# A change to a kernel

A Trainium2 kernel in raw Bass. Each change is traced through the code before it is run; then its result is given, and at the end why.

## The inputs

From the reference program:

~~~python
kernel_name = 'mk_flamingo_gated_d1_seqx_r4_4389c5'
~~~

The reference program's inputs, by name, type and shape:

~~~text
x: float32 [8, 256, 256]
ctx_1024: float32 [8, 256, 256]
mask_BxS2_bf1: bool [8, 256]
mask_BxSxS2_bf1: bool [8, 256, 256]
g_xattn: float32 [1]
g_ffn: float32 [1]
L0_xattn_Wq: float32 [256, 256]
L0_xattn_Wk: float32 [256, 256]
L0_xattn_Wv: float32 [256, 256]
L0_xattn_Wo: float32 [256, 256]
L0_xattn_bo: float32 [256]
L0_ffn_clip_x: float32 [1]
L0_ffn_clip_down: float32 [1]
L0_ffn_w_gate: float32 [704, 256]
L0_ffn_w_up: float32 [704, 256]
L0_ffn_w_down: float32 [256, 704]
~~~

## The kernel

This version passes the check below. Parts that the changes do not touch are left out, as marked.

~~~python
from contextlib import ExitStack
import concourse.bass as bass
from concourse import mybir
P = 128
ALU = mybir.AluOpType
ACT = mybir.ActivationFunctionType
AX = mybir.AxisListType
F32 = mybir.dt.float32
BF16 = mybir.dt.bfloat16
U8 = mybir.dt.uint8
RMAX = bass.bass_isa.ReduceOp.max
RADD = bass.bass_isa.ReduceOp.add
MAGIC = 12582912.0
# ... lines 14 to 16 left out
class Chain:
    def __init__(self, engine, sem):
        self.engine, self.sem, self.base, self.n = engine, sem, 0, 0
    def then(self, instruction):
        instruction.then_inc(self.sem, 1)
        self.n += 1
        return self.base + self.n
    def wait(self):
        self.engine.wait_ge(self.sem, self.base + self.n)
    def step(self, instruction):
        self.then(instruction)
        self.wait()
    def loop(self, i, per_iteration):
        self.before = self.base + self.n
        self.per = per_iteration
        self.base, self.n = self.before + i * per_iteration, 0
    def end(self, iterations):
        assert self.n == self.per, (self.n, self.per)
        self.base, self.n = self.before + iterations * self.per, 0
def flamingo_block(nc, x, ctx_in, mask_rows, mask_full, g_xattn, g_ffn, Wq, Wk, Wv, Wo, bo,
                   clip_x, clip_down, w_gate, w_up, w_down, out):
    B, S, E = x.shape
    I = w_gate.shape[0]
    H = 16
    D = E // H
    EC = E // P
    QC = S // P
    NT = B * QC
    T = B * S
    IC = -(-I // P)
# ... lines 47 to 54 left out
    NCH = 4
    CW = T // NCH
    CT = CW // P
    SCALE = float(D) ** -0.5
    assert E == 2 * P and S == 2 * P and D == 16 and CW == 512 and UNITS == 8
    scratch = nc.dram_tensor("qk_parts", (B, 2, 3, E, S), BF16).ap()
# ... lines 61 to 63 left out
    with ExitStack() as stack:
# ... lines 65 to 70 left out
        x_rows = sb("x_rows", [P, NT, E])
        w_t = sb("w_t", [P, 4, EC, E])
        v_all = sb("v_all", [P, NT, E])
        v_cur = sb("v_cur", [P, 2, QC, H, 2 * D])
        mask_u8 = sb("mask_u8", [P, NT, S], U8)
        mask_bias = sb("mask_bias", [P, NT, S], BF16)
        wgu_rows = sb("wgu_rows", [P, 2, IC, E])
        wd_rows = sb("wd_rows", [P, EC, I])
        wgu_b = sb("wgu_b", [P, 2, IC, E], BF16)
        wd_b = sb("wd_b", [P, EC, I], BF16)
        wgu_t = sb("wgu_t", [P, 2, EC, IC * P], BF16)
        wd_t = sb("wd_t", [P, IC, E], BF16)
# ... lines 83 to 85 left out
        tg_bo = sb("tg_bo", [P, E])
        wd_scale = sb("wd_scale", [P, E])
        wd_diag = sb("wd_diag", [P, EC, P])
        neg_max = sb("neg_max", [P, 2, QC, H])
        max_f = sb("max_f", [HH, 2, S])
        max_parts = sb("max_parts", [HH, 2, 2, S], BF16)
# ... lines 92 to 99 left out
        mv2 = sb("mv2", [P, NT, 2])
        rs2 = sb("rs2", [P, NT])
# ... lines 102 to 104 left out
        mask_all = sb("mask_all", [P, 1])
        full_rows = sb("full_rows", [P, 1], mybir.dt.int32)
        pad_u8 = sb("pad_u8", [NT, P], U8)
        pad_f = sb("pad_f", [NT, P])
        magic = sb("magic", [P, 1])
        minus_masked = sb("minus_masked", [P, 1])
        poison = sb("poison", [P, NT])
        gate_x = sb("gate_x", [P, NT])
        w_amax = sb("w_amax", [P, 2 * IC + EC])
        w_scale = sb("w_scale", [P, 2 * IC + EC])
        w_inv = sb("w_inv", [P, 2 * IC + EC])
        w_scale_x = sb("w_scale_x", [P, 2 * IC])
        h_max = sb("h_max", [P, NCH * IC])
        x_shift = sb("x_shift", [P, NT])
        big = sb("big", [P, IC * T])
        words = 2 * H * S // 2
        q_st = big[:, 0:words].bitcast(BF16).rearrange("p (a h s) -> p a h s", a=2, h=H)
        k_st = big[:, words:2 * words].bitcast(BF16).rearrange("p (a h s) -> p a h s", a=2, h=H)
        ctx_rows = big[:, 2 * words:2 * words + 2 * QC * E].rearrange("p (a c e) -> p a c e", a=2, c=QC)
        p_buf = big[:, 2 * words:2 * words + 4 * 2 * QC * S].rearrange("p (n a c s) -> p n a c s", n=4, a=2, c=QC)
        h_all = big[:, :].rearrange("p (c t) -> p c t", c=IC)
        arena = sb("arena", [P, 8192])
        used = [0]
        def part(size, first=False):
            used[0] = size if first else used[0] + size
            assert used[0] <= 8192
            return arena[:, used[0] - size:used[0]]
        w_rows = part(4 * EC * E, True).rearrange("p (w c e) -> p w c e", w=4, c=EC)
        xn = part(2 * QC * E).rearrange("p (a c e) -> p a c e", a=2, c=QC)
        xn_t = part(2 * EC * S).rearrange("p (a n) -> p a n", a=2)
        ctx_t = part(2 * EC * S).rearrange("p (a n) -> p a n", a=2)
        parts = part(2 * 2 * 3 * EC * S // 2).bitcast(BF16).rearrange("p (a w k n) -> p a w k n", a=2, w=2, k=3)
        resid = sb("resid", [P, 2, 2, EC * S])
        o_t = part(2 * S, True).rearrange("p (a s) -> p a s", a=2)
# ... lines 139 to 150 stand in the diff
        bank_o = pb("bank_o", [P, 512])
        bank_m = pb("bank_m", [P, 512])
        spare = (bank_o, bank_m)
        x_in = [sem(f"x_in{p}") for p in range(2)]
        c_in = [sem(f"c_in{p}") for p in range(2)]
        w_in = [sem(f"w_in{w}") for w in range(4)]
        ffn_w_in, mask_in, small_in = sem("ffn_w_in"), sem("mask_in"), sem("small_in")
        parts_out = [sem(f"parts_out{p}") for p in range(2)]
        stack_in = [[sem(f"stack_in{p}{h}") for h in range(2)] for p in range(2)]
        max_in = [sem(f"max_in{h}") for h in range(2)]
        stored = sem("stored")
        idents, consts, ones_rows = sem("idents"), sem("consts"), sem("ones_rows")
        w_tr, w_ready = sem("w_tr"), sem("w_ready")
        tanhs, tg_ready, sig_ready = sem("tanhs"), sem("tg_ready"), sem("sig_ready")
        mask_ready, pad_ready = sem("mask_ready"), sem("pad_ready")
        gate_ready, carrier = sem("gate_ready"), sem("carrier")
        all_ready, full_counted, full_ready = sem("all_ready"), sem("full_counted"), sem("full_ready")
        stats_done, rstd_done, xn_ready = sem("stats_done"), sem("rstd_done"), sem("xn_ready")
        xt_done, ct_done = sem("xt_done"), sem("ct_done")
        xn_t_ready, ctx_t_ready = sem("xn_t_ready"), sem("ctx_t_ready")
        q_done, k_done, v_done = sem("q_done"), sem("k_done"), sem("v_done")
        hi_done, mid_done, lo_done = sem("hi_done"), sem("mid_done"), sem("lo_done")
        res_done = sem("res_done")
        v_stored = sem("v_stored")
        w_scaled, w_rounded, w_whole = sem("w_scaled"), sem("w_rounded"), sem("w_whole")
        wq_tr, wq_ready = sem("wq_tr"), sem("wq_ready")
        diag_ready, diag_done, wd_scale_ready = sem("diag_ready"), sem("diag_done"), sem("wd_scale_ready")
        a_done, max_done = sem("a_done"), sem("max_done")
        mt_done, mf_done, mp_done = sem("mt_done"), sem("mf_done"), sem("mp_done")
        s_done, exp_done = sem("s_done"), sem("exp_done")
        v_ready = sem("v_ready")
        pv_done, ot_done = sem("pv_done"), sem("ot_done")
        ot_tr, nrm_done = sem("ot_tr"), sem("nrm_done")
        at_tr, at_done = sem("at_tr"), sem("at_done")
# ... lines 185 to 188 left out
        poison_sum, x_over_scale = sem("poison_sum"), sem("x_over_scale")
        xq_ready, xq_tr, xq_t_ready = sem("xq_ready"), sem("xq_tr"), sem("xq_t_ready")
        gate_done, up_done, silu_done, h_done = sem("gate_done"), sem("up_done"), sem("silu_done"), sem("h_done")
        pad_zero, h_scale_ready = sem("pad_zero"), sem("h_scale_ready")
        y_rounded, y_free, hq_ready = sem("y_rounded"), sem("y_free"), sem("hq_ready")
        down_done, y_scaled, out_ready = sem("down_done"), sem("y_scaled"), sem("out_ready")
        dve_chain, pool_chain = sem("dve_chain"), sem("pool_chain")
        G, CLIP, TG, EXPC, SIG = (scal[:, n:n + 2] for n in (0, 2, 4, 6, 8))
        AMAX, S_X, INV_X, HMAX, S_H, INV_H, OUT_S, PSUM_, PALL, TMP, TMP2 = (scal[:, n:n + 1] for n in range(10, 21))
        block = stack.enter_context(nc.Block())
        def tiles(b):
            return slice(QC * b, QC * b + QC) if isinstance(b, int) else bass.ds(b * QC, QC)
        def tile(t):
            return slice(t, t + 1) if isinstance(t, int) else bass.ds(t, 1)
        def alone(engine):
            engine.sem_inc(carrier, 1)
        def pairs(engine, first, last, step):
            with engine.Fori(0, (last - first + 1) // 2) as i:
# ... lines 207 to 209 left out
        def _(sp):
            def w_load(n, w):
                sp.dma_start(w_rows[:, n], w.rearrange("(c p) e -> p c e", p=P)).then_inc(w_in[n], 16)
            def x_load(b):
                if b >= 2:
                    sp.wait_ge(x_in[b % 2], 16 * (b // 2))
                sp.dma_start(x_rows[:, tiles(b)], x_dram[:, tiles(b)]).then_inc(x_in[b % 2], 16)
# ... lines 217 to 234 left out
            def stack_load(b, p, half):
                h = slice(HH * half, HH * half + HH)
# ... lines 237 to 263 left out
            def step(b, p, i=None, ahead=True, after=True):
                max_rows(b, p, 1)
                if after:
                    sp.wait_ge(s_done, UNITS * b + UNITS // 2)
                    stack_load(b + 2, p, 0)
                if ahead:
                    max_rows(b + 1, 1 - p, 0)
                if after:
                    sp.wait_ge(s_done, UNITS * b + UNITS)
                    stack_load(b + 2, p, 1)
# ... lines 274 to 277 left out
            step(7, 1, ahead=False, after=False)
            with sp.Fori(0, B) as b:
                sp.wait_ge(out_ready, b + 1)
                sp.dma_start(out_dram[:, tiles(b)], x_rows[:, tiles(b)]).then_inc(stored, 16)
            sp.wait_ge(stored, 16 * B)
        @block.gpsimd
        def _(pool):
# ... lines 285 to 295 left out
            def rstd(y, var, v, t, out):
                alone(pool)
                chain.step(pool.tensor_scalar(v, var, EPS, None, ALU.add))
                chain.step(pool.tensor_tensor(y, v, minus_half[:], ALU.pow))
                chain.step(pool.tensor_tensor(t, v, y, ALU.mult))
                chain.step(pool.tensor_tensor(v, t, y, ALU.mult))
                alone(pool)
                chain.step(pool.tensor_scalar(t, v, -0.5, 1.5, ALU.mult, ALU.add))
                alone(pool)
                return pool.tensor_tensor(out, y, t, ALU.mult)
# ... lines 306 to 308 left out
            def lo_parts(b, p):
                for w in range(2):
                    pool.wait_ge(mid_done, 2 * b + w + 1)
                    pool.tensor_tensor(parts[:, p, w, LO[w]], resid[:, p, w], parts[:, p, w, MID[w]],
                                       ALU.subtract).then_inc(lo_done, 1)
# ... lines 314 to 322 left out
            with pool.Fori(0, 2) as i:
# ... lines 324 to 326 left out
            chain.end(2)
# ... lines 328 to 331 left out
            def max_split(b, half):
# ... lines 333 to 335 left out
                pool.tensor_tensor(max_parts[:, half, 1], max_f[:, half], max_parts[:, half, 0],
                                   ALU.subtract).then_inc(mp_done, 1)
            def second_rstd(b):
                pool.wait_ge(row_done, b + 1)
                rstd(newton[:, 2], mv2_now[:, :, 1], newton[:, 0], newton[:, 1], rs2[:, tiles(b)]).then_inc(rs2_ready, 1)
            def step(b, p, i=None, first=False, ahead=True):
                if not first:
                    pool.wait_ge(max_in[1], 32 * b)
                max_split(b, 1)
                pool.tensor_tensor(x_rows[:, tiles(b)], x_rows[:, tiles(b)],
                                   tg_bo[:].unsqueeze(1).to_broadcast([P, QC, E]), ALU.add
                                   ).then_inc(x_res_ready, 1)
                if ahead:
                    if not first:
                        pool.wait_ge(pv_done, GROUPS * b)
                    v_copy(b + 1, 1 - p)
                    pool.wait_ge(max_in[0], 32 * (b + 1))
                    max_split(b + 1, 0)
                if not first:
                    second_rstd(b - 1)
# ... lines 356 to 362 left out
            pool.wait_ge(v_stored, B + 1)
# ... lines 364 to 367 left out
            with pool.Fori(0, 3) as i:
# ... lines 369 to 371 left out
            chain.end(3)
            step(7, 1, ahead=False)
# ... lines 374 to 377 left out
            pool.memset(h_all[ILAST:P, IC - 1], 0.0).then_inc(pad_zero, 1)
# ... lines 379 to 381 left out
            with pool.Fori(0, B) as b:
                pool.wait_ge(y_scaled, b + 5)
                pool.tensor_tensor(x_rows[:, tiles(b)], x_rows[:, tiles(b)], v_all[:, tiles(b)], ALU.add
                                   ).then_inc(out_ready, 1)
        @block.scalar
        def _(act):
# ... lines 388 to 400 left out
            act.activation(EXPC, CLIP, ACT.Exp, scale=-1.0).then_inc(tanhs, 1)
# ... lines 402 to 414 left out
            def project(b, p, j, ahead=True):
# ... lines 416 to 420 left out
                for w in range(2):
                    act.wait_ge(res_done, 2 * b + w + 3)
                    act.activation(parts[:, p, w, MID[w]], resid[:, p, w], ACT.Copy).then_inc(mid_done, 1)
                    if w == 0:
                        act.wait_ge(v_done, b + 1)
                        act.activation(v_all[:, tiles(b)], bank_o[:].rearrange("p (c e) -> p c e", c=QC), ACT.Copy
                                       ).then_inc(v_stored, 1)
                if ahead:
# ... lines 429 to 436 left out
            act.activation(mask_bias[:], mask_u8[:], ACT.Identity, scale=MASKED, bias=minus_masked[:]
                           ).then_inc(mask_ready, 1)
            def max_copy(b, half, start=False):
# ... lines 440 to 442 left out
                act.activation(max_f[:, half], bank_m[0:HH, 0:S], ACT.Copy).then_inc(mf_done, 1)
# ... lines 444 to 446 left out
            def round_weights(first, last):
                for rows, n, r in weight_pieces[first:last]:
                    act.activation(rows, rows, ACT.Identity, scale=w_inv[0:r, n:n + 1], bias=magic[0:r]
# ... lines 450 to 459 left out
            project(6, 0, 3, ahead=False)
            round_weights(10, 14)
            project(7, 1, 3, ahead=False)
            def exp(b, u, start):
# ... lines 464 to 466 left out
                act.activation(p_buf[:, u % 4], bank_b[:, 2 * (u % 2):2 * (u % 2) + 2].rearrange(
                    "p a (c s) -> p a c s", c=QC), ACT.Exp, scale=SCALE).then_inc(exp_done, 1)
            def ot_copy(b, g, start=False):
# ... lines 470 to 472 left out
                act.activation(o_t[:, g % 2], bank_o[:, 0:S], ACT.Copy).then_inc(ot_done, 1)
# ... lines 474 to 477 left out
            def ffn_weights(n):
# ... lines 479 to 484 left out
                                   bank[:, 0:2 * EC * P].rearrange("p (k f) -> p k f", k=EC)[:, :, 0:w],
                                   ACT.Copy).then_inc(wq_ready, 1)
                elif n < 9:
                    c = 2 * (n - 6)
                    w = 2 if n < 8 else 1
                    act.activation(wd_t[:, c:c + w], bank[:, 0:w * E].rearrange("p (c e) -> p c e", c=w),
                                   ACT.Copy).then_inc(wq_ready, 1)
                else:
                    act.activation(wd_t[0:ILAST, IC - 1], bank[0:ILAST, 0:E], ACT.Copy).then_inc(wq_ready, 1)
            def step(b, p, i=None, first=False, ahead=True):
                for u in range(UNITS):
                    exp(b, u, first)
                    if u == 0:
                        if not first:
                            ot_copy(b - 1, 3)
                        max_copy(b, 1, first)
                    if u == 2:
                        ot_copy(b, 0, first)
                        if not first:
                            att_copy(b - 1)
                    if u == 4:
                        ot_copy(b, 1, first)
                        if ahead:
                            max_copy(b + 1, 0)
                    if u == 6:
                        ot_copy(b, 2)
                    if not ahead and u >= 4:
                        ffn_weights(2 * (u - 4))
                        ffn_weights(2 * (u - 4) + 1)
            step(0, 0, first=True)
            pairs(act, 1, 6, step)
            step(7, 1, ahead=False)
            ot_copy(7, 3)
            ffn_weights(8)
# ... lines 519 to 535 stand in the diff
                    act.wait_ge(gate_done, u + 1)
# ... lines 537 to 558 stand in the diff
            chain = Chain(dve, dve_chain)
            dve.memset(v_cur[:, :, :, :, D:2 * D], 1.0).then_inc(consts, 1)
# ... lines 561 to 567 stand in the diff
                alone(dve)
                for c in range(QC):
                    chain.then(dve.bn_stats(stats1[:, p, c], x_rows[:, tile(b * QC + c)]))
                chain.wait()
                alone(dve)
                for c in range(QC):
                    done = dve.bn_aggr(mv1[:, p, c], stats1[:, p, c])
                done.then_inc(stats_done, 1)
            def normalise(b, p):
                dve.wait_ge(rstd_done, b + 1)
                for c in range(QC):
                    done = dve.tensor_scalar(xn[:, p, c], x_rows[:, tile(b * QC + c)].squeeze(1),
                                             mv1[:, p, c, 0:1], rs1[:, p, c:c + 1], ALU.subtract, ALU.mult)
                done.then_inc(xn_ready, 1)
            def ctx_copy(b, p):
                dve.wait_ge(ct_done, b + 1)
                dve.tensor_copy(ctx_t[:, p], bank_b[:, 2 + p]).then_inc(ctx_t_ready, 1)
            def maxima(b, p, h, bank):
                dve.wait_ge(a_done, H * b + h + 1)
                dve.tensor_reduce(neg_max[:, p, :, h], bank.rearrange("p (c s) -> p c s", c=QC),
                                  axis=AX.X, op=ALU.max, negate=True).then_inc(max_done, 1)
            def project(b, p, j, xs=True, st=True, heads=None):
                if xs:
                    normalise(b + 2, p)
                if st:
                    stats(b + 3, 1 - p, j + 1 + p)
                for w in range(2):
                    dve.wait_ge(hi_done, 2 * b + w + 1)
                    dve.tensor_tensor(resid[:, p, w], bank_a[:, w], parts[:, p, w, HI[w]], ALU.subtract
                                      ).then_inc(res_done, 1)
                    if heads:
                        maxima(0, 0, heads[w], bank_m[:])
                if heads:
                    maxima(0, 0, heads[2], bank_m[:])
# ... lines 602 to 605 left out
            def mask_sums(n):
                t = bass.ds(n * (NT // 4), NT // 4)
                chain.then(dve.tensor_reduce(mask_sum[:, t], mask_u8[:, t], axis=AX.X, op=ALU.add))
            def weight_amax(g):
                chain.then(dve.tensor_reduce(w_amax[:, bass.ds(g * IC, IC - 1)], wgu_rows[:, tile(g), 0:IC - 1].squeeze(1),
                                             axis=AX.X, op=ALU.max, apply_absolute_value=True))
                chain.then(dve.tensor_reduce(w_amax[0:ILAST, bass.ds(g * IC + (IC - 1), 1)],
                                             wgu_rows[0:ILAST, tile(g), IC - 1].squeeze(1),
                                             axis=AX.X, op=ALU.max, apply_absolute_value=True))
            chain.step(dve.memset(w_amax[:], 1.0))
            chain.then(dve.memset(h_max[:], 0.0))
# ... lines 617 to 626 left out
            with dve.Fori(0, 2) as i:
# ... lines 628 to 633 left out
            chain.end(2)
            chain.wait()
# ... lines 636 to 638 left out
            chain.step(dve.tensor_scalar(w_scale[:], w_amax[:], 1.0 / QMAX, None, ALU.mult))
            dve.reciprocal(w_inv[:], w_scale[:]).then_inc(w_scaled, 1)
            project(5, 1, 2, st=False, heads=range(4, 8))
            dve.wait_ge(tanhs, 2)
            dve.tensor_scalar(tg_bo[:], tg_bo[:], TG[:, 0:1], None, ALU.mult).then_inc(tg_ready, 1)
            chain.step(dve.tensor_scalar(EXPC, EXPC, 1.0, None, ALU.add))
            chain.then(dve.reciprocal(SIG, EXPC))
# ... lines 646 to 648 left out
            chain.step(dve.tensor_scalar(poison[:], poison[:], 0.0, None, ALU.mult))
            dve.tensor_reduce(PSUM_, poison[:], axis=AX.X, op=ALU.add).then_inc(poison_sum, 1)
            dve.tensor_scalar(gate_x[:], poison[:], TG[:, 0:1], None, ALU.add).then_inc(gate_ready, 1)
# ... lines 652 to 655 left out
            def reciprocals(b, g):
                dve.wait_ge(ot_tr, GROUPS * b + g + 1)
                chain.then(dve.reciprocal(rec[:, g % 2], rows[:, :, :, D]))
            def divide(b, p, g):
                chain.wait()
                dve.tensor_tensor(att[:, p, :, 4 * D * g:4 * D * (g + 1)].rearrange("p c (h d) -> p c h d", h=4),
                                  rows[:, :, :, 0:D],
                                  rec[:, g % 2].unsqueeze(3).to_broadcast([P, QC, 4, D]), ALU.mult
                                  ).then_inc(nrm_done, 1)
            def residual(b):
                dve.wait_ge(x_res_ready, b + 1)
                dve.wait_ge(wo_done, b + 1)
                for c in range(QC):
                    t = tile(b * QC + c)
                    done = dve.scalar_tensor_tensor(x_rows[:, t].squeeze(1), bank_m[:, c * E:(c + 1) * E],
                                                    gate_x[:, t], x_rows[:, t].squeeze(1), ALU.mult, ALU.add)
                done.then_inc(x2_done, 1)
            def row_stats(b, c):
                dve.wait_ge(x2_done, b + 1)
                alone(dve)
                chain.then(dve.bn_stats(stats2[:, c], x_rows[:, tile(b * QC + c)]))
            def row_means(b):
                chain.wait()
                dve.wait_ge(rs2_ready, b + 1)
                alone(dve)
                for c in range(QC):
                    chain.then(dve.bn_aggr(mv2_now[:, c], stats2[:, c]))
            def centre(b):
                chain.wait()
                chain.then(dve.tensor_copy(mv2[:, tiles(b)], mv2_now[:]))
                for c in range(QC):
                    chain.then(dve.tensor_scalar(centred[:, c], x_rows[:, tile(b * QC + c)].squeeze(1),
                                                 mv2_now[:, c, 0:1], None, ALU.subtract))
            def row_maxima(b):
                chain.wait()
                dve.tensor_reduce(row_max[:, tiles(b)], centred[:], axis=AX.X, op=ALU.max, apply_absolute_value=True
                                  ).then_inc(row_done, 1)
            def whole_weights(u):
                ranges = ((wgu_b[:, :, 0:IC - 1], wgu_rows[:, :, 0:IC - 1]),
                          (wgu_b[0:ILAST, :, IC - 1], wgu_rows[0:ILAST, :, IC - 1]), (wd_b[:], wd_rows[:]))
                if u == 0:
                    dve.wait_ge(w_rounded, 2 * IC + EC)
                    for whole, rounded in ranges:
                        chain.then(dve.tensor_scalar(whole, rounded, -MAGIC, None, ALU.add))
                if u == 2:
                    chain.wait()
# ... lines 702 to 704 left out
                if u == 3:
                    for c in range(EC):
                        done = dve.tensor_scalar(wd_diag[:, c], ident_f[:], w_scale[:, 2 * IC + c:2 * IC + c + 1],
                                                 None, ALU.mult)
                    done.then_inc(diag_ready, 1)
            def step(b, p, first=False, ahead=True):
                before = not first
                for u in range(UNITS):
                    if u == 0 and before:
                        reciprocals(b - 1, 2)
                    if u == 2 and before:
                        reciprocals(b - 1, 3)
                    if u == 4 and before:
                        residual(b - 1)
                    if u == 5 and before:
                        row_stats(b - 1, 0)
                    if u == 6:
                        if before:
                            row_means(b - 1)
                        reciprocals(b, 0)
                    if u == 7:
                        reciprocals(b, 1)
                    if ahead:
                        maxima(b + 1, 1 - p, 2 * u, bank_a[:, 0])
                    if u == 0 and before:
                        divide(b - 1, 1 - p, 2)
                    if u == 2 and before:
                        divide(b - 1, 1 - p, 3)
                    if u == 5 and before:
                        row_stats(b - 1, 1)
                    if u == 6:
                        divide(b, p, 0)
                        if before:
                            centre(b - 1)
                    if u == 7:
                        divide(b, p, 1)
                    if ahead:
                        maxima(b + 1, 1 - p, 2 * u + 1, bank_a[:, 1])
                    if not ahead:
                        whole_weights(u)
                if before:
                    row_maxima(b - 1)
            step(0, 0, first=True)
            with dve.Fori(0, 3) as i:
                chain.loop(i, 22)
                step(i * 2 + 1, 1)
                step(i * 2 + 2, 0)
            chain.end(3)
            step(7, 1, ahead=False)
            for g in (2, 3):
                reciprocals(7, g)
                divide(7, 1, g)
            residual(7)
            for c in range(QC):
                row_stats(7, c)
            row_means(7)
            centre(7)
            row_maxima(7)
            dve.wait_ge(rs2_ready, B + 1)
            dve.wait_ge(row_done, B)
            chain.step(dve.tensor_tensor(row_max[:], row_max[:], rs2[:], ALU.mult))
            dve.tensor_reduce(TMP, row_max[:], axis=AX.X, op=ALU.max).then_inc(amax_part, 1)
            dve.wait_ge(diag_done, 1)
            dve.tensor_copy(wd_scale[:], bank_o[:, 0:E]).then_inc(wd_scale_ready, 1)
            def quant_scale(amax, sigmoid, scale, inverse):
                chain.step(dve.tensor_scalar(scale, amax, sigmoid, 1.0 / QMAX, ALU.mult, ALU.mult))
                chain.step(dve.reciprocal(inverse, scale))
            dve.wait_ge(amax_all, 2)
            chain.step(dve.tensor_tensor(AMAX, AMAX, PALL, ALU.add))
# ... lines 774 to 790 stand in the diff
                r, u = (P if c < IC - 1 else ILAST), n * IC + c
# ... lines 792 to 798 stand in the diff
                    dve.wait_ge(silu_done, u + 4)
                    dve.scalar_tensor_tensor(h_all[0:r, c, bass.ds(n * CW, CW)], up_banks[c % 3][0:r],
                                             w_scale_x[0:r, IC + c:IC + c + 1], silu[0:r, c % 3],
# ... lines 802 to 817 stand in the diff
            quant_scale(HMAX, SIG[:, 1:2], S_H, INV_H)
            chain.step(dve.tensor_scalar(OUT_S, S_H, TG[:, 1:2], None, ALU.mult)
# ... lines 820 to 830 stand in the diff
                for b in (2 * n, 2 * n + 1):
                    dve.wait_ge(down_done, b + 1)
                    dve.tensor_tensor(v_all[:, tiles(b)], bank_b[:, b % 4].rearrange("p (c e) -> p c e", c=QC),
                                      wd_scale[:].unsqueeze(1).to_broadcast([P, QC, E]), ALU.mult
                                      ).then_inc(y_scaled, 1)
            whole(0)
            for n in range(1, NCH):
                whole(n)
                scale_down(n - 1)
            scale_down(NCH - 1)
        @block.tensor
        def _(pe):
            mm, tr = nc.tensor.matmul, nc.tensor.transpose
            pe.wait_ge(idents, 4)
            def weight_tr(n):
                pe.wait_ge(w_in[n], 16)
                for k in range(EC):
                    for f in range(EC):
                        done = tr(spare[n % 2][:, k * E + f * P:k * E + (f + 1) * P],
                                  w_rows[:, n, f, k * P:(k + 1) * P], ident_f[:])
                done.then_inc(w_tr, 1)
            def x_tr(b, p, j):
                pe.wait_ge(xn_ready, b + 1)
                for k in range(EC):
                    for c in range(QC):
                        done = tr(bank_b[:, p, k * S + c * P:k * S + (c + 1) * P],
                                  xn[:, p, c, k * P:(k + 1) * P], ident_f[:])
                done.then_inc(xt_done, 1)
                pe.wait_ge(c_in[p], 16 * j + 16)
                for k in range(EC):
                    for c in range(QC):
                        done = tr(bank_b[:, 2 + p, k * S + c * P:k * S + (c + 1) * P],
                                  ctx_rows[:, p, c, k * P:(k + 1) * P], ident_f[:])
                done.then_inc(ct_done, 1)
# ... lines 865 to 872 left out
            def early_scores(h):
# ... lines 874 to 879 left out
                for c in range(QC):
                    to = bank_m[:, c * S:(c + 1) * S]
# ... lines 882 to 884 left out
            def project(b, p, j, ahead=True, heads=None):
                for w, (src, ready, done) in enumerate(((xn_t, xn_t_ready, q_done), (ctx_t, ctx_t_ready, k_done))):
                    pe.wait_ge(ready, b + 1)
                    pe.wait_ge(res_done, 2 * b + w + 1)
                    for f in range(EC):
                        for k in range(EC):
                            last = mm(bank_a[:, w, f * S:(f + 1) * S], w_t[:, w, k, f * P:(f + 1) * P],
                                      src[:, p, k * S:(k + 1) * S], start=(k == 0), stop=(k == EC - 1))
# ... lines 893 to 895 left out
                pe.wait_ge(v_stored, b + 1)
                for c in range(QC):
                    for k in range(EC):
                        last = mm(bank_o[:, c * E:(c + 1) * E], ctx_t[:, p, k * S + c * P:k * S + (c + 1) * P],
# ... lines 900 to 903 left out
                if ahead:
# ... lines 905 to 914 left out
            with pe.Fori(0, 2) as i:
# ... lines 916 to 924 left out
            pe.wait_ge(v_stored, 7)
# ... lines 926 to 930 left out
            project(6, 0, 3, ahead=False, heads=range(8, 12))
            project(7, 1, 3, ahead=False, heads=range(12, 16))
            pe.wait_ge(ones_rows, 1)
            def ffn_weights(n):
# ... lines 935 to 948 left out
                else:
                    cs = ((0, 1), (2, 3), (4,), (5,))[n - 6]
                    for a, c in enumerate(cs):
                        r = P if c < IC - 1 else ILAST
                        for f in range(EC):
                            done = tr(bank[0:r, a * E + f * P:a * E + (f + 1) * P],
                                      wd_b[:, f, c * P:c * P + r], ident_b[:])
                done.then_inc(wq_tr, 1)
            def attend(masked):
                def scores_for_max(b, p, j, h, start=False):
# ... lines 959 to 962 left out
                    for c in range(QC):
                        to = bank_a[:, h % 2, c * S:(c + 1) * S]
                        done = mm(to, q_st[0:KR, p, h, c * P:(c + 1) * P], k_st[0:KR, p, h], start=True,
                                  stop=not masked)
                        if masked:
                            done = mm(to, ident_b[:], mask_bias[:, tile(b * QC + c)].squeeze(1), start=False, stop=True)
                    done.then_inc(a_done, 1)
                def scores_for_exp(b, p, h, start=False):
# ... lines 971 to 975 left out
                    for k in range(QC):
                        to = bank_b[:, h % 4, k * S:(k + 1) * S]
                        done = mm(to, k_st[0:KM, p, h, k * P:(k + 1) * P], q_st[0:KM, p, h], start=True,
                                  stop=not masked)
                        for c in range(QC if masked else 0):
                            done = mm(to[:, c * P:(c + 1) * P],
                                      mask_bias[:, tile(b * QC + c), k * P:(k + 1) * P].squeeze(1), ident_b[:],
# ... lines 983 to 985 left out
                def product_with_v(b, p, g, start=False):
# ... lines 987 to 991 left out
                    for k in range(QC):
                        for n in range(4):
                            h = 4 * g + n
                            done = mm(bank_o[n * 2 * D:(n + 1) * 2 * D, 0:S], v_cur[:, p, k, h],
# ... lines 996 to 1004 left out
                def att_tr(b, p, used):
                    pe.wait_ge(*used)
                    for f in range(EC):
                        for c in range(QC):
                            done = tr(bank_m[:, f * S + c * P:f * S + (c + 1) * P],
# ... lines 1010 to 1012 left out
                def project_out(b, used):
                    pe.wait_ge(*used)
                    pe.wait_ge(at_done, b + 1)
                    for c in range(QC):
                        for f in range(EC):
                            done = mm(bank_m[:, c * E:(c + 1) * E], att_t[:, f, c * P:(c + 1) * P], w_t[:, 3, f],
# ... lines 1019 to 1021 left out
                def step(b, p, j, used, first=False, ahead=True):
                    for u in range(UNITS):
                        for h in (2 * u, 2 * u + 1):
                            scores_for_exp(b, p, h, first)
                            if ahead:
                                scores_for_max(b + 1, 1 - p, j + p, h)
                        if u == 0 and not first:
                            product_with_v(b - 1, 1 - p, 3)
                        if u in (2, 4, 6):
                            product_with_v(b, p, u // 2 - 1, first and u == 2)
                        if u == 0:
                            used = max_tr(b, p, 1, used)
                        if u == 1 and not first:
                            used = back_tr(b - 1, 3, used)
                        if u == 2 and not first:
                            used = att_tr(b - 1, 1 - p, used)
                        if u == 3 and not first:
                            used = project_out(b - 1, used)
                        if u == 4 and ahead:
                            used = max_tr(b + 1, 1 - p, 0, used)
                        if u >= 5:
                            used = back_tr(b, u - 5, used)
                        if not ahead and u >= 4:
                            ffn_weights(2 * (u - 4))
                            ffn_weights(2 * (u - 4) + 1)
                    return used
                pe.wait_ge(res_done, 2 * B + 2)
                pe.wait_ge(v_stored, B + 1)
                used = step(0, 0, 0, (mf_done, 1), first=True)
                with pe.Fori(0, 3) as i:
# ... lines 1052 to 1054 left out
                used = step(7, 1, 3, (nrm_done, GROUPS * 7 - 1), ahead=False)
# ... lines 1056 to 1059 left out
                used = att_tr(7, 1, used)
                used = project_out(7, used)
                return used
            pe.wait_ge(full_ready, 1)
            full = pe.value_load(full_rows[0:1, 0:1], min_val=0, max_val=P * S)
            with pe.If(full == P * S):
                used = attend(False)
            with pe.Else():
                attend(True)
            pe.wait_ge(*used)
            pe.wait_ge(diag_ready, 1)
            mm(bank_o[:, 0:E], ones_f[:], wd_diag[:].rearrange("p c e -> p (c e)"), start=True, stop=True
               ).then_inc(diag_done, 1)
            pe.wait_ge(wq_ready, 10)
            pe.wait_ge(wd_scale_ready, 1)
            def xq_transpose(n):
                pe.wait_ge(xq_ready, n + 1)
                bank = bank_m[:].bitcast(BF16)
                for k in range(EC):
                    for t in range(CT):
                        done = tr(bank[:, k * CW + t * P:k * CW + (t + 1) * P], xq_b[:, t, k * P:(k + 1) * P],
                                  ident_b[:])
                done.then_inc(xq_tr, 1)
            xq_transpose(0)
            up_banks = (bank_b[:, 3], bank_a[:, 0], bank_a[:, 1])
            def gate_up(n, ahead=True):
                pe.wait_ge(xq_t_ready, n + 1)
                for c in range(IC):
                    r, u = (P if c < IC - 1 else ILAST), n * IC + c
                    for g, (to, free, done) in enumerate(((bank_b[0:r, c % 3], silu_done, gate_done),
                                                          (up_banks[c % 3][0:r], h_done, up_done))):
                        pe.wait_ge(free, u + 1)
                        alone(pe)
                        for k in range(EC):
# ... lines 1094 to 1100 stand in the diff
            gate_up(NCH - 1, ahead=False)
# ... lines 1102 to 1110 stand in the diff
                                      start=(f == 0), stop=(f == IC - 1))
                    last.then_inc(down_done, 1)
            pe.wait_ge(pad_zero, 2)
            pairs(pe, 0, 3, down)
_INS = ['x', 'ctx_1024', 'mask_BxS2_bf1', 'mask_BxSxS2_bf1', 'g_xattn', 'g_ffn', 'L0_xattn_Wq', 'L0_xattn_Wk',
        'L0_xattn_Wv', 'L0_xattn_Wo', 'L0_xattn_bo', 'L0_ffn_clip_x', 'L0_ffn_clip_down', 'L0_ffn_w_gate',
        'L0_ffn_w_up', 'L0_ffn_w_down']
def kernel(**inputs):
    import numpy as _np
    import concourse.bacc as _bacc
    from concourse import mybir as _mybir
    from concourse.bass_utils import run_bass_kernel_spmd as _run
    nc = _bacc.Bacc("TRN2", target_bir_lowering=False, num_devices=1)
    arrays, args = {}, []
    for name in _INS:
        a = _np.ascontiguousarray(inputs[name])
        if a.dtype == _np.bool_:
            a = a.view(_np.uint8)
        arrays[f"in_{name}"] = a
        args.append(nc.dram_tensor(f"in_{name}", a.shape, _mybir.dt.from_np(a.dtype), kind="ExternalInput").ap())
    shape = inputs['x'].shape
    out = nc.dram_tensor("out_0", shape, _mybir.dt.float32, kind="ExternalOutput").ap()
    flamingo_block(nc, *args, out)
    r = _run(nc, [arrays], core_ids=[0])
    return r.results[0]["out_0"]
~~~

## The check

Each version is built for the chip and then run in the instruction-level simulator with its race detector on. The run must end, and the outputs must be finite and agree with the reference within bounds. A version can fail by a data race, a semaphore race, a deadlock, NaN or inf, wrong values, a read of memory that it has not written, or a refusal by the build. The simulator fills memory that was never written with NaN and refuses most reads of bytes that still belong to an earlier tile.

## Change 1, to the kernel above

~~~diff
--- before.py
+++ after.py
@@ -139,12 +139,12 @@
         att = part(2 * QC * E).rearrange("p (a c e) -> p a c e", a=2, c=QC)
         att_t = part(EC * S).rearrange("p (c s) -> p c s", c=EC)
         centred = part(QC * E).rearrange("p (c e) -> p c e", c=QC)
-        xq = part(CT * E, True).rearrange("p (t e) -> p t e", t=CT)
+        xq = part(2 * CT * E, True).rearrange("p (a t e) -> p a t e", a=2, t=CT)
         xq_b = part(CT * E // 2).bitcast(BF16).rearrange("p (t e) -> p t e", t=CT)
         xq_t = part(EC * T // 2).bitcast(BF16).rearrange("p (c t) -> p c t", c=EC)
         silu = part(3 * CW).rearrange("p (a t) -> p a t", a=3)
         h_round = wgu_rows[:].rearrange("p g c e -> p (g c e)").rearrange(
-            "p (a c t) -> p a c t", a=2, c=IC)
+            "p (a c t) -> p a c t", a=CT, c=IC)
         hq = part(IC * T // 2, True).bitcast(BF16).rearrange("p (c t) -> p c t", c=IC)
         bank_a = pb("bank_a", [P, 2, 512])
         bank_b = pb("bank_b", [P, 4, 512])
@@ -519,17 +519,15 @@
             ffn_weights(9)
             att_copy(7)
             act.wait_ge(scale_ready, 1)
-            def over_scale(n):
-                for t in range(CT):
-                    done = act.activation(xq[:, t], x_rows[:, tile(n * CT + t)].squeeze(1), ACT.Identity,
-                                          scale=rs2[:, tile(n * CT + t)], bias=x_shift[:, tile(n * CT + t)])
-                done.then_inc(x_over_scale, 1)
+            def over_scale(n, t, a=0):
+                return act.activation(xq[:, a, t], x_rows[:, tile(n * CT + t)].squeeze(1), ACT.Identity,
+                                      scale=rs2[:, tile(n * CT + t)], bias=x_shift[:, tile(n * CT + t)])
             def xq_copy(n):
                 act.wait_ge(xq_tr, n + 1)
                 act.activation(xq_t[:, :, bass.ds(n * CW, CW)],
                                bank_m[:].bitcast(BF16).rearrange("p (k t) -> p k t", k=EC), ACT.Copy
                                ).then_inc(xq_t_ready, 1)
-            def silus(n, ahead=True):
+            def silus(n, copy=True, scale=False):
                 for c in range(IC):
                     u = n * IC + c
                     r = P if c < IC - 1 else ILAST
@@ -537,22 +535,28 @@
                     act.wait_ge(h_done, u + 1)
                     act.activation(silu[0:r, c % 3], bank_b[0:r, c % 3], ACT.Silu,
                                    scale=w_scale_x[0:r, c:c + 1]).then_inc(silu_done, 1)
-                    if c == 0 and ahead:
-                        act.wait_ge(xq_ready, n + 1)
-                        over_scale(n + 1)
-                    if c == 4 and ahead:
+                    if scale and c == 0:
+                        act.wait_ge(xq_ready, n + 2)
+                    if scale and c < CT:
+                        done = over_scale(n + 2, c)
+                        if c == CT - 1:
+                            done.then_inc(x_over_scale, 1)
+                    if c == 1 and copy:
                         xq_copy(n + 1)
-            over_scale(0)
+            for t in range(CT):
+                done = over_scale(1, t, 1)
+            done.then_inc(x_over_scale, 1)
             xq_copy(0)
-            with act.Fori(0, NCH - 1) as n:
-                silus(n)
-            silus(NCH - 1, ahead=False)
+            with act.Fori(0, 2) as n:
+                silus(n, scale=True)
+            silus(2)
+            silus(3, copy=False)
             act.wait_ge(h_scale_ready, 1)
             with act.Fori(0, NCH) as n:
-                for q in range(2):
-                    b = n * 2 + q
-                    act.wait_ge(y_free, b + 1)
-                    act.activation(h_round[:, q], h_all[:, :, bass.ds(b * S, S)], ACT.Identity,
+                for q in range(CT):
+                    t = n * CT + q
+                    act.wait_ge(y_free, t + 1)
+                    act.activation(h_round[:, q], h_all[:, :, bass.ds(t * P, P)], ACT.Identity,
                                    scale=INV_H, bias=magic[:]).then_inc(y_rounded, 1)
         @block.vector
         def _(dve):
@@ -561,7 +565,7 @@
             dve.memset(minus_masked[:], -MASKED).then_inc(consts, 1)
             dve.memset(magic[:], MAGIC).then_inc(consts, 1)
             dve.memset(ones_f[:], 1.0).then_inc(consts, 1)
-            for s, n in ((res_done, 2), (v_stored, 1), (h_done, 3), (y_free, 2), (y_scaled, 4)):
+            for s, n in ((res_done, 2), (v_stored, 1), (h_done, 3), (y_free, CT), (y_scaled, 4)):
                 dve.sem_inc(s, n)
             def stats(b, p, j):
                 dve.wait_ge(x_in[p], j * 16 + 16)
@@ -774,17 +778,22 @@
             quant_scale(AMAX, SIG[:, 0:1], S_X, INV_X)
             chain.step(dve.tensor_scalar(rs2[:], rs2[:], INV_X, None, ALU.mult))
             dve.scalar_tensor_tensor(x_shift[:], mv2[:, :, 0], -1.0, rs2[:], ALU.mult, ALU.mult).then_inc(scale_ready, 1)
-            chain.step(dve.tensor_scalar(w_scale_x[:], w_scale[:, 0:2 * IC], S_X, None, ALU.mult))
-            def quantise(n):
-                dve.wait_ge(x_over_scale, n + 1)
-                if not isinstance(n, int):
-                    dve.wait_ge(xq_tr, n)
-                chain.then(dve.tensor_scalar(xq_b[:], xq[:], MAGIC, MAGIC, ALU.add, ALU.subtract))
-            def clip(n):
+            def quantise(n, a=0):
+                dve.wait_ge(xq_tr, n)
+                dve.wait_ge(x_over_scale, n)
+                chain.then(dve.tensor_scalar(xq_b[:], xq[:, a], MAGIC, MAGIC, ALU.add, ALU.subtract))
+            def clip():
                 chain.wait()
                 dve.tensor_scalar(xq_b[:], xq_b[:], QMAX, -QMAX - 1, ALU.min, ALU.max).then_inc(xq_ready, 1)
-            quantise(0)
-            clip(0)
+            for t in range(CT):
+                chain.then(dve.tensor_scalar(xq[:, 0, t], x_rows[:, t], mv2[:, t, 0:1], rs2[:, t:t + 1],
+                                             ALU.subtract, ALU.mult))
+            chain.wait()
+            chain.then(dve.tensor_scalar(xq_b[:], xq[:, 0], MAGIC, MAGIC, ALU.add, ALU.subtract))
+            chain.then(dve.tensor_scalar(w_scale_x[:], w_scale[:, 0:2 * IC], S_X, None, ALU.mult))
+            clip()
+            quantise(1, 1)
+            clip()
             up_banks = (bank_b[:, 3], bank_a[:, 0], bank_a[:, 1])
             dve.wait_ge(pad_zero, 2)
             def h_maximum(n, c):
@@ -792,7 +801,7 @@
                 dve.wait_ge(h_done, u + 4)
                 chain.then(dve.tensor_reduce(h_max[0:r, tile(u)], h_all[0:r, c, bass.ds(n * CW, CW)], axis=AX.X, op=ALU.max,
                                              apply_absolute_value=True))
-            def products(n, ahead=True):
+            def products(n, ahead=False):
                 for c in range(IC):
                     r, u = (P if c < IC - 1 else ILAST), n * IC + c
                     dve.wait_ge(up_done, u + 1)
@@ -802,16 +811,17 @@
                                              ALU.mult, ALU.mult).then_inc(h_done, 1)
                     if c:
                         h_maximum(n, c - 1)
-                    if ahead and c == 1:
-                        quantise(n + 1)
-                    if ahead and c == 2:
-                        clip(n + 1)
+                    if ahead and c == IC - 2:
+                        quantise(n + 2)
+                    if ahead and c == IC - 1:
+                        clip()
                 h_maximum(n, IC - 1)
-            with dve.Fori(0, NCH - 1) as n:
+            with dve.Fori(0, 2) as n:
                 chain.loop(n, IC + 1)
-                products(n)
-            chain.end(NCH - 1)
-            products(NCH - 1, ahead=False)
+                products(n, ahead=True)
+            chain.end(2)
+            products(2)
+            products(3)
             chain.wait()
             dve.tensor_reduce(TMP2, h_max[:], axis=AX.X, op=ALU.max).then_inc(amax_part, 1)
             dve.wait_ge(amax_all, 3)
@@ -820,11 +830,11 @@
                        )
             dve.tensor_scalar(wd_scale[:], wd_scale[:], OUT_S, None, ALU.mult).then_inc(h_scale_ready, 1)
             def whole(n):
-                for b in (2 * n, 2 * n + 1):
-                    t = slice(b * S, (b + 1) * S)
-                    dve.wait_ge(y_rounded, b + 1)
-                    dve.tensor_scalar(hq[:, :, t], h_round[:, b % 2], -MAGIC, None, ALU.add).then_inc(y_free, 1)
-                    dve.wait_ge(y_free, b + 3)
+                for i in range(n * CT, (n + 1) * CT):
+                    t = slice(i * P, (i + 1) * P)
+                    dve.wait_ge(y_rounded, i + 1)
+                    dve.tensor_scalar(hq[:, :, t], h_round[:, i % CT], -MAGIC, None, ALU.add).then_inc(y_free, 1)
+                    dve.wait_ge(y_free, i + CT + 1)
                     dve.tensor_scalar(hq[:, :, t], hq[:, :, t], QMAX, -QMAX - 1, ALU.min, ALU.max
                                       ).then_inc(hq_ready, 1)
             def scale_down(n):
@@ -1094,7 +1104,7 @@
                             last = mm(to, wgu_t[:, g, k, c * P:c * P + r], xq_t[:, k, bass.ds(n * CW, CW)],
                                       start=(k == 0), stop=(k == EC - 1))
                         last.then_inc(done, 1)
-                    if ahead and c == 3:
+                    if ahead and c == 0:
                         xq_transpose(n + 1)
             with pe.Fori(0, NCH - 1) as n:
                 gate_up(n)
@@ -1102,9 +1112,9 @@
             def down(n, p, i=None):
                 for q in range(2):
                     b = n * 2 + q
-                    pe.wait_ge(hq_ready, b + 1)
                     pe.wait_ge(y_scaled, b + 1)
                     for c in range(QC):
+                        pe.wait_ge(hq_ready, b * QC + c + 1)
                         for f in range(IC):
                             last = mm(bank_b[:, 2 * p + q, c * E:(c + 1) * E],
                                       hq[:, f, bass.ds(b * S + c * P, P)], wd_t[:, f],
~~~

### Trace

1. The diff, hunk by hunk.
 - Arena: `xq` doubles to [P,2,CT,E], moving `xq_b`, `xq_t` and `silu`; `h_round` goes from two slots of 256 columns to CT slots of 128.
 - ACT: `over_scale(n, t, a)` does one tile. `silus` spreads it over c=0..3 for chunk n+2 and moves `xq_copy` from c=4 to c=1. Chunk 1 is scaled first, into a=1. The rounding loop does P-column pieces.
 - DVE start: `y_free` begins at CT.
 - DVE: chunk 0 is normalised on DVE; `w_scale_x` moves; `quantise` and `clip` are re-timed; two loop trips plus two unrolled `products`; `whole` works on P columns.
 - PE: `xq_transpose(n + 1)` moves from c=3 to c=0; `down` waits on `hq_ready` per c.

2. Sizes. E=256, S=256, CW=512, so T=2048, CT=4, NT=16, QC=2. The `ffn_weights` tuple of pieces 0 to 5 gives IC=6. Arena words: `xq` 0–2048, `xq_b` 2048–2560, `xq_t` 2560–4608, `silu` 4608–6144; the assertion limit is 8192. `hq` is 6·2048/2 = 6144. `h_round` has 2·6·256 = 3072 words = 4·6·128, so the split is exact.

3. Does the new layout land on live bytes? The attention pieces are `o_t` 0–512, `att` 512–1536, `att_t` 1536–2048, `centred` 2048–2560. DVE writes `xq[:, 0]` and ACT writes `xq[:, 1]` (1024–2048) after `scale_ready`, which follows `residual(7)` and its wait `wo_done`. The output projection and everything it needed has therefore finished. `centred` is last read by `row_maxima(7)`, and `dve.wait_ge(row_done, B)` precedes. `silu` now also covers 5120–6144, part of the old `parts`; those were stored, reloaded through `stack_in` and consumed by the scores long before. No live bytes are hit.

4. DVE's own chunk 0. It reads `x_rows[:, t]`, `mv2[:, t, 0:1]` and `rs2[:, t:t + 1]`. `rs2` comes from a `chain.step`, so it is complete; `mv2` came from chained copies waited on; `x_rows` from `residual`, with `x2_done` waited in `row_stats`. Both pointer scalars are fp32, which meets the skill's rule of one dtype. (x−mean)·rs2 equals the ACT form rs2·x − mean·rs2 apart from rounding. The four results are covered by `chain.wait()` before the MAGIC rounding reads `xq[:, 0]`.

5. `w_scale_x` is no longer a `step`. Can ACT read it early? `clip()` begins with `chain.wait()`, covering it, and only then raises `xq_ready` to 1. The silu needs `gate_done`, which needs `xq_t_ready`, `xq_tr` and that `xq_ready`. DVE's later reads follow the same wait. Ordered.

6. Chunk 1. `quantise(1, 1)` waits `xq_tr`≥1 and `x_over_scale`≥1. The first is the transpose of chunk 0, so `xq_b` is free; the second is ACT's fourth activation into a=1. The skill describes the ACT queue as strict FIFO, and the previous version also put its increment on the last of four. PE's transpose 0 needs only `xq_ready`≥1, `wq_ready` and `wd_scale_ready`, all produced earlier, so there is no cycle. `clip()` makes `xq_ready` 2.

7. Trip n=0. ACT c=0: silu, then waits `xq_ready`≥2 and writes `xq[:, 0, 0]` for chunk 2. The old reader, the first rounding, precedes clip 0, so reuse is safe. PE: gate and up c=0, then transpose 1 under `xq_ready`≥2; `gate_up(0)` had waited `xq_t_ready`≥1, so ACT has finished reading `bank_m`. `xq_tr` becomes 2. ACT c=1: `xq_copy(1)` waits 2, and PE issues that transpose before gate c=1, so nothing circles. ACT c=3 raises `x_over_scale` to 2.

8. DVE in that trip. At c=4, `quantise(2)` waits `xq_tr`≥2 and `x_over_scale`≥2. ACT reaches c=3 with `h_done`≥4, initial 3 plus the first product, already issued. At c=5 `clip()` waits the chain and raises `xq_ready` to 3. Chained instructions per trip: five plus one maxima and one quantise, 7 = `IC + 1`, so `chain.end(2)` holds its assertion.

9. Trip n=1 and the tail. ACT c=0 waits `xq_ready`≥3. That clip needs DVE product c=5 of trip 0, whose silu ACT has already issued. Chunk 3 then overwrites `xq[:, 0]` only after chunk 2 was rounded. PE transpose 2 waits `xq_ready`≥3; ACT copies at `xq_tr`≥3. `quantise(3)` waits `xq_tr`≥3 and `x_over_scale`≥3; the clip makes `xq_ready` 4. `gate_up(2)` transposes chunk 3 and `silus(2)` copies it at `xq_tr`≥4. `silus(3, copy=False)` and `gate_up(NCH - 1, ahead=False)` agree on doing nothing more. Transposes, copies and clips each total four.

10. Could PE be stuck at c=0 of trip 1, holding the clip it needs? For u=6 it needs `h_done`≥7, product 3, before the transposes. Clip 2 needs `up_done`≥6, issued in trip 0. No circle. The silu credit's initial increment is in lines left out, but its counting is untouched.

11. Rounding. ACT t=0..3 pass on `y_free`=4; t=4 needs 5, which DVE piece 0 gives. DVE piece i waits `y_rounded`≥i+1, increments `y_free` to i+5, then waits `i + CT + 1` = i+5, matching for i=0 and i=15. Slots are q on ACT and `i % CT` on DVE, the same slot. The last needed value is 16 on `hq_ready`.

12. `down`: b=0,c=0 waits `hq_ready`≥1 and reads columns 0–127; b=0,c=1 waits 2 and reads 128–255; b=7,c=1 waits 16 and reads 1920–2047, piece 15. The bank credit `y_scaled`≥b+1 remains ahead of the first matmul. `scale_down(0)` comes after `whole(1)`, whose inputs require `y_free` up to 8, all given by `whole(0)`; `down_done`≥2 needs `hq_ready` 4. No hang.

13. `hq` over the enlarged buffers: `xq_t` readers end with `up_done`, `silu` readers with `h_done` awaited in `h_maximum`, `xq` and `xq_b` readers with the chain and `xq_tr`. DVE holds these before `quant_scale(HMAX, ...)`.

14. Weighing. No unordered access, impossible count or illegal operand emerged. The riskiest new access is ACT overwriting `xq[:, 0]` two chunks ahead; `act.wait_ge(xq_ready, n + 2)` closes it, because each clip waits for the chain containing the rounding that read the old contents. The forecast is a pass.

Verdict before the run: it passes the check (chance of passing: 90 in 100).

### Result

The version passed the check.

## Why change 1 passed

A near version failed with a data race:

~~~text
RaceCondition: Single-core race (core 0)
READ(w_scale_x) without proper synchronization with prior op WRITE(w_scale_x) which is DVE instruction #395, but this READ is only synchronized with DVE instructions through #394.
Prior Instruction I-2247 : DVE TensorScalarPtr out=[dt.float32@w_scale_x_set:[[12, 128], [1, 12]]] in=[dt.float32@w_scale_set:[[14, 128], [1, 12]], dt.float32@scal_set+11:[[24, 128], [1, 1]]] op0=AluOpType.mult reverse0=False op1=AluOpType.bypass reverse1=False apply_transpose=False is_tensor_scalar_addr=False is_scalar_tensor_tensor=False is_tensor_tensor_scan=False negate_second_output=False  update:S[dve_chain]++1
[cut]
~~~

From that version to this one:

~~~diff
--- before.py
+++ after.py
@@ -791,6 +791,6 @@
             chain.wait()
             chain.then(dve.tensor_scalar(xq_b[:], xq[:, 0], MAGIC, MAGIC, ALU.add, ALU.subtract))
+            chain.then(dve.tensor_scalar(w_scale_x[:], w_scale[:, 0:2 * IC], S_X, None, ALU.mult))
             clip()
-            chain.then(dve.tensor_scalar(w_scale_x[:], w_scale[:, 0:2 * IC], S_X, None, ALU.mult))
             quantise(1, 1)
             clip()
~~~

The weakest place is `w_scale_x`. The old kernel completed its write with `chain.step(...)` before `quantise` and `clip`. The change makes it a bare `chain.then`, so DVE does not wait for it until a later `chain.wait()`. In the version that passed, the write stands before the first `clip()`. That function starts with `chain.wait()` and only then issues the instruction that raises `xq_ready` to 1. The first Silu, which reads `scale=w_scale_x[0:r, c:c + 1]`, lies behind `gate_done`, `xq_t_ready`, `xq_tr` and that `xq_ready`.

The near version issues the write after the first `clip()`. The message says the READ is ordered only through DVE instruction #394, while the write is #395. The code makes #394 the clip that raises `xq_ready`. The reader's line is cut; it is likely the ACT Silu. The second `clip()` does wait for the write through its `chain.wait()`, but the first gate product needs only `xq_ready` at 1.

The deciding rule, from code and message: a semaphore increment says nothing of work issued after the instruction that carries it. The Trainium skill's architecture page says engines run in parallel and synchronise only through semaphores. A chip run of either version is not run.

The trace in hindsight. The forecast was right. Step 5 decided it: it follows `gate_done`, `xq_t_ready`, `xq_tr` and `xq_ready` back to the wait in `clip()`. Recounted: silu at 4608 to 6144, seven chained instructions per trip, and `y_free` at i+5 all agree. Step 14 ranked the reuse of `xq[:, 0]` as riskiest, and the near version's fault was the place step 5 closed. Step 10 rested on left-out lines for the initial credit of `silu_done`, and step 3 partly on left-out lines for the `parts` reloads. The pass settles these two doubts in the simulator only.

To carry over. When a completed step becomes a bare chained instruction, find the first semaphore increment that releases a reader on another engine and check that the chained instruction is issued before the compute instruction that carries this increment.
